# A change to a kernel

A Trainium2 kernel in Tile for eight cores. Each change is traced through the code before it is run; then its result is given, and at the end why.

## The inputs

From the reference program:

~~~python
kernel_name = 'mk_decoder_preln_d1_seqx_r2_029c3d'
~~~

The reference program's inputs, by name, type and shape, before any split over the cores:

~~~text
x: bfloat16 [4, 1024, 512]
ctx_1024: bfloat16 [4, 1024, 512]
L0_attn_Wqkv: bfloat16 [512, 1536]
L0_attn_bqkv: bfloat16 [1536]
L0_attn_Wout: bfloat16 [512, 512]
L0_attn_bout: bfloat16 [512]
L0_xattn_wq: bfloat16 [512, 512]
L0_xattn_bq: bfloat16 [512]
L0_xattn_wk: bfloat16 [512, 512]
L0_xattn_bk: bfloat16 [512]
L0_xattn_wv: bfloat16 [512, 512]
L0_xattn_bv: bfloat16 [512]
L0_xattn_wo: bfloat16 [512, 512]
L0_xattn_bo: bfloat16 [512]
L0_xattn_pos_bias: bfloat16 [1024, 1024]
L0_xattn_gamma: bfloat16 [512]
L0_xattn_beta: bfloat16 [512]
L0_xattn_w1: bfloat16 [512, 2048]
L0_xattn_b1: bfloat16 [2048]
L0_xattn_w2: bfloat16 [2048, 512]
L0_xattn_b2: bfloat16 [512]
L0_ffn_w1: bfloat16 [2048, 512]
L0_ffn_conv_w: bfloat16 [2048, 1, 3]
L0_ffn_conv_b: bfloat16 [2048]
L0_ffn_w2: bfloat16 [512, 2048]
~~~

## The kernel

This version passes the check below. Parts that the changes do not touch are left out, as marked.

~~~python
import math
import numpy as np
import concourse.tile as tile
from concourse import mybir, bass
from concourse.masks import make_identity
from concourse.libnrt import PhysicalAddress, get_dma_mask_from_physical, logical_to_physical_core_id
AF = mybir.ActivationFunctionType
ALU = mybir.AluOpType
AX = mybir.AxisListType
BF = mybir.dt.bfloat16
F16 = mybir.dt.float16
F32 = mybir.dt.float32
E = mybir.EngineType
G8 = [list(range(8))]
NH = 16
HALF = 512
EPS = 1e-5
# ... lines 18 to 32 left out
def _core_table():
# ... lines 34 to 45 left out
        t[hf, :, 162:178] = -sl * math.sqrt(32.0)
        dq, dk = (up, dn) if hf == 0 else (dn, up)
        t[hf, :, 34:98] = np.exp(-dq[:, :, None] * sl).reshape(128, 64)
        t[hf, :, 98:162] = np.exp(-dk[:, :, None] * sl).reshape(128, 64)
# ... lines 50 to 55 stand in the diff
        tag = tag or name
        return self.pool.tile(list(shape), dt, name=name, tag=tag, bufs=bufs, offset=self.AT[tag])
def weave(chains, skew):
    n = max(len(c) for c in chains) + skew * (len(chains) - 1)
    for t in range(n):
        for a, c in enumerate(chains):
            i = t - skew * a
            if 0 <= i < len(c) and c[i] is not None:
                c[i]()
def kernel(tc, ins, outs):
    with tc.manual_schedule(engines={E.PE, E.Activation, E.DVE, E.Pool}):
        _body(tc, ins, outs)
def _body(tc, ins, outs):
    import ml_dtypes
    from contextlib import ExitStack
    nc = tc.nc
    pe, dve, act, pool, sp = nc.tensor, nc.vector, nc.scalar, nc.gpsimd, nc.sync
    alib_d = nc.inline_tensor(_alibi_table().astype(ml_dtypes.bfloat16), name="alibi_tab")
    core_d = nc.inline_tensor(_core_table(), name="core_tab")
    hf_sp = sp.partition_id() % 2
    def mm(out, lhsT, rhs, start, stop, **kw):
        pe.matmul(out, lhsT=lhsT, rhs=rhs, start=start, stop=stop, skip_group_check=True, **kw)
# ... lines 78 to 81 left out
        cc.remote_dma(out, in_, remote_sem=sem, pid=tgt.pnc, routing_id=tgt.rid,
                      dma_engine_mask=get_dma_mask_from_physical(int(arm) % 128, ph))
    with ExitStack() as top:
        cp = top.enter_context(tc.sbuf_pool(name="const", bufs=1))
        rp0 = top.enter_context(tc.sbuf_pool(name="rp0", bufs=1, side="right"))
        midst = ExitStack()
        mp = midst.enter_context(tc.sbuf_pool(name="mid", bufs=1, side="right"))
        st_s = ExitStack()
# ... lines 90 to 101 stand in the diff
        for i in range(14):
            mm(wps[:, 0, :], warm[:, 0:128], warm[:], True, True)
        x_t = mp.tile([128, 4, 512], BF, name="x_t")
        xv = ins["x"][0].rearrange("(g p) d -> p g d", p=128)
        for g in range(4):
            sp.dma_start(out=x_t[:, g, :], in_=xv[:, g, :])
        wqkv = stp.tile([128, 4, 1536], BF, name="wqkv")
        wqkv_v = ins["L0_attn_Wqkv"].rearrange("(c p) n -> p c n", p=128)
        for j in (1, 0, 2):
            sp.dma_start(out=wqkv[:, :, 512 * j:512 * j + 512], in_=wqkv_v[:, :, 512 * j:512 * j + 512])
        vrow = cp.tile([60, 128], BF, name="vrow")
        o = 0
        for nm, n in (("L0_attn_bqkv", 12), ("L0_xattn_bq", 4), ("L0_xattn_bv", 4), ("L0_xattn_gamma", 4), ("L0_xattn_beta", 4), ("L0_xattn_b1", 16), ("L0_ffn_conv_b", 16)):
            act.dma_start(out=vrow[o:o + n, :], in_=ins[nm].rearrange("(j p) -> j p", p=128))
            o += n
        crow = cp.tile([16, 128, 3], BF, name="crow")
        act.dma_start(out=crow[:], in_=ins["L0_ffn_conv_w"].rearrange("(j p) o t -> j p (o t)", p=128))
        w1n = mp.tile([128, 2, 512], BF, name="w1n")
        sp.dma_start(out=w1n[:], in_=ins["L0_ffn_w1"].rearrange("(a p) d -> p a d", p=128))
        w2n = mp.tile([128, 4, 256], BF, name="w2n")
        sp.dma_start(out=w2n[:], in_=ins["L0_ffn_w2"].rearrange("(a p) d -> p a d", p=128))
        al = []
        def load_al(hp):
            t = ap_.tile([128, 2, 896], BF, name="al", bufs=4)
            src = bass.AP(alib_d[:].tensor, 1024 * 2 * hp, [[1, 128], [1024, 2], [1, 896]])
            sp.dma_start(out=t[:], in_=src)
            al.append(t)
# ... lines 129 to 131 left out
        sp.dma_start(out=ctab[:].rearrange("p (o k) -> p o k", o=1), in_=core_d[:].rearrange("h p k -> p h k")[:, bass.ds(hf_sp, 1), :])
# ... lines 133 to 135 left out
        sp.dma_start(out=wout[:], in_=ins["L0_attn_Wout"].rearrange("(c p) n -> p c n", p=128))
        pw = mp.tile([128, 4, 3, 128], BF, name="pw")
        pbv = ins["L0_xattn_pos_bias"]
        sp.dma_start(out=pw[:, 0, 0, :], in_=pbv[0:128, 384:512])
        sp.dma_start(out=pw[:, 3, 2, :], in_=pbv[384:512, 512:640])
        for a in range(4):
            lo, hi = max(a - 1, 0), min(a + 1, 3)
            sp.dma_start(out=pw[:, a, lo - a + 1:hi - a + 2, :],
                         in_=pbv[128 * a:128 * a + 128, bass.ds(hf_sp * 512 + 128 * lo, 128 * (hi - lo + 1))])
        xw = {}
        for nm in ("wk", "wq", "wv"):
            xw[nm] = mp.tile([128, 4, 512], BF, name="x_" + nm)
# ... lines 148 to 163 stand in the diff
        vpo = ap_.tile([128, 4, NH, 33], BF, name="vpo")
        dve.memset(vpo[:, :, :, 32:33], 1.0)
        vpr = ap_.tile([128, 4, NH, 33], BF, name="vpr")
        vps = ap_.tile([128, 4, NH, 33], BF, name="vps")
        ident32 = cp.tile([128, 128], F32, name="ident32")
        pool.tensor_copy(ident32[:], ident[:])
# ... lines 170 to 173 left out
        def ln_small(src, tag, nb=True):
            d = {}
            def s1():
                d["st"] = cp.tile([128, 6], F32, name="st", bufs=4)
                dve.bn_stats(d["st"][:], src())
            def s2():
# ... lines 180 to 189 stand in the diff
                    dve.scalar_tensor_tensor(d["nb"][:], d["mv"][:, 0:1], -1.0, d["rs"][:], ALU.mult, ALU.mult)
            return d, [s1, s2, s3, s4]
        xnT = stp.tile([128, 4, 512], BF, name="xnT")
        kTo = ap_.tile([128, 4, 512], BF, name="kTo")
        kTr = ap_.tile([128, 4, 512], BF, name="kTr")
        qT = ap_.tile([128, 4, 512], BF, name="qT")
        def ln1_chain(g):
            d, ch = ln_small(lambda: x_t[:, g, :], "a", nb=False)
            def norm():
                d["xn"] = stp.tile([128, 512], BF, name="xn", bufs=2)
                dve.tensor_scalar(d["xn"][:], x_t[:, g, :], d["mv"][:, 0:1], d["rs"][:], ALU.subtract, ALU.mult)
            def tp():
                pt = d["pt"] = psA.tile([128, 4, 128], BF, name="pt", tag="mm", bufs=2)
                for c in range(4):
                    pe.transpose(pt[:, c, :], d["xn"][:, 128 * c:128 * c + 128], ident[:])
            def ev():
                act.copy(xnT[:, :, 128 * g:128 * g + 128], d["pt"][:])
            return ch[:3] + [None, norm, tp, ev]
        weave([ln1_chain(g) for g in range(4)], 2)
        vcol = cp.tile([128, 60], F32, name="vcol")
        pt = psA.tile([128, 60], BF, name="ptv", tag="mm", bufs=2)
        pe.transpose(pt[:], vrow[:], ident[0:60, 0:60])
        dve.tensor_copy(vcol[:], pt[:])
        bqk, bqx, gam_c, bet_c, b1_c = vcol[:, 0:12], vcol[:, 12:16], vcol[:, 20:24], vcol[:, 24:28], vcol[:, 28:44]
        convb_c = vcol[:, 44:60]
        def proj(kind, j):
            d = {}
            def a(c0):
                def f():
                    if c0 == 0:
                        d["ps"] = psA.tile([128, 512], F32, name="ps", tag="mm", bufs=2)
                    for c in (c0, c0 + 1):
                        if kind == "v":
                            mm(d["ps"][:], xnT[:, c, 128 * j:128 * j + 128], wqkv[:, c, 1024:1536], c == 0, c == 3)
                        else:
                            o = 512 if kind == "k" else 0
                            mm(d["ps"][:], wqkv[:, c, o + 128 * j:o + 128 * j + 128], xnT[:, c, :], c == 0, c == 3)
                return f
            def e():
                if kind == "v":
                    dve.tensor_copy(vpo[:, j, :, 0:32], d["ps"][:].rearrange("p (h d) -> p h d", h=NH))
                else:
                    o, dst = (4, kTo) if kind == "k" else (0, qT)
                    if kind == "q" and j == 0:
                        act.activation(dst[:, j, :], d["ps"][:], AF.Identity, bias=bqk[:, o + j:o + j + 1])
                    else:
                        dve.tensor_scalar(dst[:, j, :], d["ps"][:], bqk[:, o + j:o + j + 1], None, ALU.add)
# ... lines 237 to 241 left out
        act.activation(junk[:], w1n[:].rearrange("p a b -> p (a b)"), AF.Abs, accum_out=wsum[:, 0:1])
        act.activation(junk[:], w2n[:].rearrange("p a b -> p (a b)"), AF.Abs, accum_out=wsum[:, 1:2])
# ... lines 244 to 248 left out
        sched = defaultdict(list)
# ... lines 250 to 261 left out
        def xch(part):
            def f():
                js = slice(2 * part, 2 * part + 2)
                outs_ = [kTr[:, js, :]] + ([vpr[:]] if part == 0 else [])
                with tc.collective(replica_groups=G8, shared_outs=outs_, sems=2, stream="kv%d" % part) as cc:
                    for arm in tc.SwitchCoreId([E.Pool]):
                        r = arm.logical % 8
                        p2p(cc, kTr[:, js, :], kTo[:, js, :], cc.sems[0], arm, r ^ 1)
                        if part == 0:
                            p2p(cc, vpr[:], vpo[:], cc.sems[1], arm, r ^ 1)
                    cc.wait_inc(cc.sems[0], 16, acquire=[kTr[:, js, :]])
                    if part == 0:
                        cc.wait_inc(cc.sems[1], 16, acquire=[vpr[:]])
# ... lines 275 to 286 left out
        def corrf(i):
            def f():
                ps = bank()
                for k in range(8):
                    mm(ps[:], noff[:], w2q[:, 4 * i + k // 2, k % 2, :], k == 0, k == 7)
                if i == 0:
                    dve.tensor_copy(corr[:], ps[:])
                else:
                    dve.tensor_tensor(corr[:], corr[:], ps[:], ALU.add)
            return f
        wst = cp.tile([128, 2], F32, name="wst")
        wd = {}
        def wq0():
            dve.tensor_reduce(wst[:], wsg[:].rearrange("p r f -> p f r"), AX.X, ALU.add)
        def wq1():
            psw = psA.tile([128, 2], F32, name="psw", tag="mm", bufs=2)
# ... lines 303 to 305 left out
        def wq2(k, part):
            def f():
                src = (w1n, w2n)[k][:].rearrange("p a b -> p (a b)")
                if part == 0:
                    wd[k] = mp.tile([128, 1024], F16, name="qt1", bufs=1)
                    dve.tensor_scalar(wd[k][:], src, winv[:, k:k + 1], 1536.0, ALU.mult, ALU.add)
                else:
                    dve.tensor_scalar(src, wd[k][:], 1536.0, -1.0, ALU.subtract, ALU.max)
                    dve.tensor_scalar(src, src, 1.0, None, ALU.min)
            return f
        def wtr(k):
            d = {}
            def a(i):
                def f():
                    if i == 0:
                        d["pt"] = psA.tile([128, 8, 128], BF, name="ptw", tag="mm", bufs=2)
                    for n in range(4 * i, 4 * i + 4):
                        src = w1n[:, n % 2, 128 * (n // 2):128 * (n // 2) + 128] if k == 0 else w2n[:, n % 4, 128 * (n // 4):128 * (n // 4) + 128]
                        pe.transpose(d["pt"][:, n, :], src, ident[:])
                return f
            def e():
                dst = w1s if k == 0 else w2s
                dve.tensor_copy(dst[:].rearrange("p a b -> p (a b)"), d["pt"][:].rearrange("p a b -> p (a b)"))
# ... lines 329 to 332 left out
                i2 = cc.remote_dma_broadcast_einops(w2q[:], w2s[:], remote_sem=cc.sems[0], repeat="R p a f -> S p R a f")
                cc.wait_inc(cc.sems[0], i1 + i2, acquire=[w1q[:], w2q[:]])
        gk = ctab[:, 98:162].rearrange("p (a h) -> p a h", a=4)
        fq = ctab[:, 34:98].rearrange("p (a h) -> p a h", a=4)
# ... lines 337 to 343 stand in the diff
        def ew1():
            for a in range(4):
                pool.tensor_tensor(pw[:, a, :, :], pw[:, a, :, :], mk[:], ALU.mult)
            pool.tensor_scalar(pw[:, 0, 0, :], pw[:, 0, 0, :], ctab[:, 0:1], None, ALU.mult)
            pool.tensor_scalar(pw[:, 3, 2, :], pw[:, 3, 2, :], ctab[:, 1:2], None, ALU.mult)
        def ew2_(a):
            def f():
                dve.tensor_reduce(wmx[:, a:a + 1], pw[:, a, :, :].rearrange("p n j -> p (n j)"), AX.X, ALU.max)
# ... lines 352 to 356 left out
        def ew3(a):
            def f():
                act.activation(pw[:, a, :, :], pw[:, a, :, :], AF.Exp, bias=wmx[:, a:a + 1])
                if a == 0:
                    pool.tensor_scalar(pw[:, 0, 0, :], pw[:, 0, 0, :], ctab[:, 0:1], None, ALU.mult)
                if a == 3:
                    pool.tensor_scalar(pw[:, 3, 2, :], pw[:, 3, 2, :], ctab[:, 1:2], None, ALU.mult)
            return f
        def ew4(a):
            d = {}
            def f():
                d["pt"] = psA.tile([128, 3, 128], BF, name="pt3", tag="mm", bufs=2)
                for n in range(3):
                    pe.transpose(d["pt"][:, n, :], pw[:, a, n, :], ident[:])
            def e():
                v = ewT[:, a, 2, :]
                dst = bass.AP(v.tensor, v.offset, [v.ap[0], [256, 3], [1, 128]])
                dve.tensor_copy(dst, d["pt"][:])
            return [f, e]
        def ew5a():
            dve.tensor_tensor(c8[:], ctab[:, 2:34].rearrange("p (a b) -> p a b", a=4), cc_t[:].unsqueeze(2).broadcast_to([128, 4, 8]), ALU.mult)
        def ew5b():
# ... lines 379 to 385 stand in the diff
        def dcvf(i):
            def f():
                dve.tensor_scalar(dcv[:, i // 3, i % 3, :], ident[:], convwf[:, i % 3, i // 3:i // 3 + 1], None, ALU.mult)
            return f
        def misc2():
            pt = psA.tile([128, 3, 16], BF, name="ptc", tag="mm", bufs=2)
            for t in range(3):
                pe.transpose(pt[:, t, :], crow[:, :, t], ident[0:16, 0:16])
            dve.tensor_copy(convwf[:], pt[:])
        def al_rev(hp, g):
            v = al[hp][:, :, 128 * g:128 * g + 512]
            (p0, p1), (h0, h1), _ = v.ap
            return bass.AP(v.tensor, v.offset + 511, [[p0, p1], [h0, h1], [-1, 512]])
        ao = mp.tile([128, 4, 512], BF, name="ao")
        aoT = mp.tile([128, 4, 512], BF, name="aoT")
# ... lines 401 to 424 left out
        def aot(c):
            d = {}
            def f():
                d["pt"] = psA.tile([128, 4, 128], BF, name="pta", tag="mm", bufs=2)
                for a in range(4):
                    pe.transpose(d["pt"][:, a, :], ao[:, a, 128 * c:128 * c + 128], ident[:])
            def e():
                dve.tensor_scalar(aoT[:, c, :], d["pt"][:].rearrange("p a t -> p (a t)"), vcol[:, 8 + c:9 + c], None, ALU.add)
            return [f, e]
        def pv(i):
            hp, sd, g = steps[i]
            if g == 0:
                accs[hp, sd] = psA.tile([128, 4, 2, 33], F32, name="acc%d" % sd, bufs=1)
# ... lines 438 to 441 left out
            if g == 3:
# ... lines 443 to 445 left out
                else:
# ... lines 447 to 449 left out
                    dve.tensor_tensor(os_[:], os_[:], tmp[:], ALU.add)
                    rc = ap_.tile([128, 4, 2], F32, name="rc", bufs=2)
                    dve.reciprocal(rc[:], os_[:, :, :, 32])
                    dve.tensor_tensor(ao[:, :, 64 * hp:64 * hp + 64].rearrange("p a (r d) -> p a r d", r=2), os_[:, :, :, 0:32],
# ... lines 454 to 464 left out
        def g_b():
            with nc.allow_low_precision("one term"):
                dve.tensor_reduce(bones[:], ident[:].rearrange("p (b j) -> p b j", b=4), AX.X, ALU.add)
        def g_sq(k, c):
            def f():
                src = (qT, kTo, kTr)[k]
                sqs[k, c] = ap_.tile([128, 512], BF, name="sqs", bufs=2)
                t = sqs[k, c]
                pool.tensor_tensor(t[:], src[:, c, :], src[:, c, :], ALU.mult)
            return f
        def g_fd(k, c):
            def f():
                t = sqs[k, c]
                dve.tensor_tensor(t[:, 0:256], t[:, 0:256], t[:, 256:512], ALU.max)
                sqf[k, c] = ap_.tile([128, 128], BF, name="sqf", bufs=4)
                dve.tensor_tensor(sqf[k, c][:], t[:, 0:128], t[:, 128:256], ALU.max)
            return f
        def g_mm(k, c):
            def f():
                ps = psA.tile([4, 128], F32, name="psg", tag="mm", bufs=2)
                mm(ps[:], bones[:], sqf[k, c][:], True, True)
                dve.tensor_reduce(gm_[:, k, c:c + 1], ps[:], AX.X, ALU.max)
            return f
        def g_v():
# ... lines 489 to 494 left out
            dve.tensor_reduce(gd["s"][:], b[:], AX.X, ALU.add)
        def g_w():
            ps = psA.tile([1, 1], F32, name="psv", tag="mm", bufs=2)
            mm(ps[:], onesf[0:4, 0:1], gd["s"][:], True, True)
            dve.tensor_scalar(vi[:], ps[:], 16.0, None, ALU.add)
        at(20, g_b)
        for a in range(4):
            at(27 + 2 * a, lambda a=a: pool.tensor_tensor(x_t[:, a, :], x_t[:, a, :], bo_b[:, 0, :], ALU.add))
# ... lines 503 to 509 left out
        def exact_attention():
# ... lines 511 to 513 left out
            dve.tensor_tensor(sh[:], ctab[:, 0:1], ctab[:, 1:2], ALU.subtract)
            dve.tensor_scalar(sh[:], sh[:], 512.0, None, ALU.mult)
            dist = ap_.tile([128, 2, 512], F16, name="xdist", tag="pm", bufs=4)
            with tc.For_i(0, 4, 1) as a:
                dve.tensor_copy(dist[:, 0, :], base[:])
                dve.tensor_scalar(dist[:, 1, :], base[:], sh[:], None, ALU.add)
                for sd in range(2):
                    dve.scalar_tensor_tensor(dist[:, sd, :], dist[:, sd, :], -1.0, dist[:, sd, :], ALU.mult, ALU.max)
                dve.tensor_scalar(base[:], base[:], 128.0, None, ALU.add)
                with tc.For_i(0, 4, 1) as j:
# ... lines 524 to 533 left out
                    for h in range(4):
                        rr = 32 * h
                        sc = [psA.tile([128, 512], F32, name="xsc", tag="mm", bufs=2) for _ in range(2)]
                        th = [ap_.tile([128, 512], F32, name="xt", tag="pr", bufs=5) for _ in range(2)]
# ... lines 538 to 540 left out
                        for sd in range(2):
                            dve.scalar_tensor_tensor(th[sd][:], dist[:, sd, :], slj[:, h:h + 1], sc[sd][:], ALU.mult, ALU.add)
                            dve.tensor_reduce(m_[:, sd:sd + 1], th[sd][:], AX.X, ALU.max)
# ... lines 544 to 546 left out
                        for sd in range(2):
                            act.activation(p_[:, 4 * sd:4 * sd + 4, :].rearrange("p n k -> p (n k)"), th[sd][:], AF.Exp, bias=m_[:, 2:3], scale=isq)
                        pt = psA.tile([128, 8, 128], BF, name="xpt", tag="acc0", bufs=1)
                        for n in range(8):
                            pe.transpose(pt[:, n, :], p_[:, n, :], ident[:])
                        pT = ap_.tile([128, 8, 128], BF, name="xpT", tag="pr", bufs=5)
                        dve.tensor_copy(pT[:], pt[:])
                        acc = psA.tile([128, 33], F32, name="xacc", tag="acc1", bufs=1)
# ... lines 555 to 559 left out
                    dve.tensor_copy(ao[:, bass.ds(a, 1), bass.ds(j * 128, 128)], aoj[:].rearrange("p (o d) -> p o d", o=1))
# ... lines 561 to 564 left out
        for i, (hp, sd, g) in enumerate(steps):
            j, r0 = hp // 2, 2 * (hp % 2)
            kk = (kTo, kTr)[sd]
            sc = psA.tile([128, 2, 512], F32, name="sc", bufs=2)
# ... lines 569 to 572 left out
            act.activation(pr[:], sc[:], AF.Exp, scale=isq)
            for f in sched.pop(i, ()):
# ... lines 575 to 583 left out
            if i == 10:
                st_s.close()
            if i >= LAG:
                pv(i - LAG)
        ops = {}
        def mpre(i):
            for k in (2 * i, 2 * i + 1):
                ps = ops[k] = psA.tile([128, 512], F32, name="ops%d" % k)
                mm(ps[:], ident[:], x_t[:, k, :], True, False)
# ... lines 593 to 595 left out
                mpre(i - len(steps) + 2)
        viol = nc.values_load(vi[0:1, 0:1], min_val=0, max_val=16)
        with tc.If(viol > 0, preferred_fallthrough_block=True):
            exact_attention()
# ... lines 600 to 608 stand in the diff
        bp = af_s.enter_context(tc.sbuf_pool(name="aft", bufs=1, reuse_waits="tile"))
        x1 = late.tile([128, 4, 512], F32, name="x1")
        x2 = late.tile([128, 4, 512], F32, name="x2")
        xqT = late.tile([128, 4, 512], BF, name="xqT")
        wo = wp.tile([128, 4, 512], BF, name="wo")
        sp.dma_start(out=wo[:], in_=ins["L0_xattn_wo"].rearrange("(c p) n -> p c n", p=128))
        w1 = wp.tile([128, 4, 2048], BF, name="w1")
        sp.dma_start(out=w1[:], in_=ins["L0_xattn_w1"].rearrange("(c p) n -> p c n", p=128))
        emN = wp.tile([128, 4, 512], BF, name="emN")
        embT = mp.tile([128, 4, 512], BF, name="embT")
        def op_chain(a):
            ts = slice(128 * a, 128 * a + 128)
            d = {}
            d["ps"] = ops[a]
            e, ch = ln_small(lambda: d["ps"][:], "b")
            def m0():
                for c in range(4):
                    mm(d["ps"][:], aoT[:, c, ts], wout[:, c, :], False, c == 3)
            def cpx():
                act.copy(x1[:, a, :], d["ps"][:])
            def norm():
                e["xn"] = bp.tile([128, 512], BF, name="xnb", bufs=2)
                act.activation(e["xn"][:], d["ps"][:], AF.Identity, bias=e["nb"][:], scale=e["rs"][:])
            def em():
                dve.tensor_tensor(emN[:, a, :], e["xn"][:], ctxt[:, a, :], ALU.add)
            def tp():
                e["pt"] = bank((128, 4, 128), BF)
                for c in range(4):
# ... lines 637 to 662 stand in the diff
            cc.wait_inc(cc.sems[0], 16, acquire=[kmr[:]])
        sg = bp.tile([128, 4, 512], BF, name="sg")
        bqh = cp.tile([128, 4], F32, name="bqh")
        dve.tensor_scalar(bqh[:], bqx, 0.5, None, ALU.mult)
        oneh = bp.tile([128, 4, 4], BF, name="oneh")
        dve.memset(oneh[:], 0.0)
        for b in range(4):
            dve.memset(oneh[:, b, b:b + 1], 1.0)
# ... lines 671 to 677 stand in the diff
                mm(ps[:], xw["wq"][:, c, 128 * m:128 * m + 128], embT[:, c, :], c == 0, c == 3)
            act.activation(sg[:, m, :], ps[:], AF.Tanh, bias=bqh[:, m:m + 1], scale=0.5)
            dve.tensor_scalar(sg[:, m, :], sg[:, m, :], 0.5, 0.5, ALU.mult, ALU.add)
        BO = (0, 3, 1, 2)
        pvs = {}
        for b in BO:
            ps = pvs[b] = bank()
            for c in range(4):
                mm(ps[:], embT[:, c, 128 * b:128 * b + 128], xw["wv"][:, c, :], c == 0, False)
            mm(ps[:], ones_row[:], rows[:, 1, :], False, True)
        km = cp.tile([128, 4], F32, name="km")
        dve.tensor_tensor(km[:], kmx[:], kmr[:], ALU.max)
        dve.tensor_scalar(km[:], km[:], -1.0, None, ALU.mult)
        ekT = bp.tile([128, 4, 512], BF, name="ekT")
        for m in range(4):
            act.activation(ekT[:, m, :], kps[m][:], AF.Exp, bias=km[:, m:m + 1])
        spb = None
        pte = {}
        for b in BO:
            pte[b] = bank((128, 4, 128), BF)
            for m in range(4):
                pe.transpose(pte[b][:, m, :], ekT[:, m, 128 * b:128 * b + 128], ident[:])
            src = pte[b][:].rearrange("p m t -> p (m t)")
            act.copy(xe[:, b, 1, :], src)
# ... lines 702 to 710 left out
        spb = [bank((4, 512)) for _ in range(2)]
        for i, b in enumerate(BO):
            for k in range(2):
                mm(spb[k][:], oneh[:, b, :], xe[:, b, k, :], i == 0, i == 3)
        act.copy(s8[0:4, 0, :], spb[0][:])
        act.copy(s8[0:4, 1, :], spb[1][:])
        with tc.collective(replica_groups=G8, shared_outs=[s8[4:8, :, :]], sems=1, stream="s3b") as cc:
            for arm in tc.SwitchCoreId([E.Pool]):
                r = arm.logical % 8
                p2p(cc, s8[4:8, :, :], s8[0:4, :, :], cc.sems[0], arm, r ^ 1)
            cc.wait_inc(cc.sems[0], 16, acquire=[s8[4:8, :, :]])
        for a in range(4):
            pool.tensor_tensor(emN[:, a, :], emN[:, a, :], bo_b[:, 1, :], ALU.add)
        for a in range(4):
            pool.tensor_tensor(x1[:, a, :], x1[:, a, :], gb_b[:, 1, :], ALU.add)
        nd = {}
        for k in (1, 0):
            for m in range(4):
                ps = nd[m, k] = bank()
                ms = slice(128 * m, 128 * m + 128)
# ... lines 731 to 733 left out
        yT = bp.tile([128, 4, 512], BF, name="yT")
# ... lines 735 to 737 left out
        for k in (1, 0):
            for m in range(4):
                ps = nd[m, k]
                ms = slice(128 * m, 128 * m + 128)
                mm(ps[:, 0:128], xh[:, 0, k, ms], ewT[:, 0, 2, :], False, False)
                mm(ps[:, 384:512], xh[:, 1, k, ms], ewT[:, 5, 0, :], False, False)
                mm(ps[:], s8[:, k, ms], cf8[:], False, True)
                if k == 1:
                    rds[m] = bp.tile([128, 512], F32, name="rd%d" % m)
                    act.activation(rds[m][:], ps[:], AF.Ln)
                    if m == 3:
                        for n in range(4):
                            rdb[n] = ekT[:, n, :]
                            act.activation(rdb[n], rds[n][:], AF.Exp, scale=-1.0)
                else:
                    tns[m] = bp.tile([128, 512], BF, name="tn%d" % m)
                    dve.tensor_tensor(tns[m][:], ps[:], sg[:, m, :], ALU.mult)
                    if m > 1:
                        yTf(m - 2)
        yTf(2)
        yTf(3)
# ... lines 759 to 765 stand in the diff
            d = {}
            e, ch = ln_small(lambda: d["ps"][:], "c")
            def m0():
                ps = d["ps"] = bank()
                for c in range(4):
                    mm(ps[:], yT[:, c, ts], wo[:, c, :], c == 0, False)
                mm(ps[:], ident[:], emN[:, a, :], False, True)
            def norm():
                e["zn"] = wp.tile([128, 512], BF, name="zn", bufs=4)
# ... lines 775 to 795 stand in the diff
        fp1 = ff_s.enter_context(tc.sbuf_pool(name="ff1", bufs=1, reuse_waits="tile"))
        w2 = fp1.tile([128, 16, 512], BF, name="w2")
        sp.dma_start(out=w2[:], in_=ins["L0_xattn_w2"].rearrange("(c p) n -> p c n", p=128))
        h1T = fp1.tile([128, 16, 512], BF, name="h1T")
        for h in range(2):
            hs_ = slice(256 * h, 256 * h + 256)
            for m2 in range(8):
                if h == 0 and m2 in (4, 5):
                    for f in woc[m2 - 2][1]:
                        f()
                ps = bank()
                for k in range(2):
                    m = 2 * m2 + k
                    for c in range(4):
                        mm(ps[:, 256 * k:256 * k + 256], w1[:, c, 128 * m:128 * m + 128], aT[:, c, hs_], k == 0 and c == 0, c == 3)
# ... lines 811 to 813 left out
                act.activation(h1T[:, m, hs_], ps[:, 0:256], AF.Relu, bias=b1_c[:, m:m + 1])
                dve.tensor_scalar(h1T[:, m + 1, hs_], ps[:, 256:512], b1_c[:, m + 1:m + 2], 0.0, ALU.add, ALU.max)
        hpq = {}
        s1536 = cp.tile([128, 1], F32, name="s1536")
        dve.memset(s1536[:], 1536.0)
        def sm1(nm, n=1):
            return cp.tile([128, n], F32, name=nm, bufs=4)
        def f1_chain(a):
            ts = slice(128 * a, 128 * a + 128)
            d = {}
            e, ch = ln_small(lambda: d["ps"][:], "d", nb=False)
            e2, ch2 = ln_small(lambda: x2[:, a, :], "e", nb=False)
            def m0():
                ps = d["ps"] = bank()
                for c in range(16):
                    mm(ps[:], h1T[:, c, ts], w2[:, c, :], c == 0, False)
                mm(ps[:], ones_row[:], rows[:, 0, :], False, False)
                for c in range(4):
                    mm(ps[:, 128 * c:128 * c + 128], aT[:, c, ts], ident[:], False, c == 3)
            def gm():
                d["t1"] = fp1.tile([128, 512], BF, name="t1d", bufs=2)
# ... lines 835 to 856 stand in the diff
            def sc2_():
# ... lines 858 to 864 stand in the diff
            def sc4_():
                d["b"] = sm1("sb")
                dve.tensor_scalar(d["b"][:], d["nm"][:], d["s"][:], 1536.0, ALU.mult, ALU.add)
            def q1():
                d["q16"] = fp1.tile([128, 512], F16, name="q16", bufs=3)
                act.activation(d["q16"][:], x2[:, a, :], AF.Identity, bias=d["b"][:], scale=d["s"][:])
            def q2():
                d["xq"] = fp1.tile([128, 512], BF, name="xq", bufs=4)
# ... lines 873 to 884 stand in the diff
        weave([chs[a][0] + ([None] * (3 * SK + 2 - a * SK - len(chs[a][0])) + chs[a][1] if a < 2 else []) for a in range(4)], SK)
        def w1q_l(c, m):
            return w1q[:, c, m // 2, 128 * (m % 2):128 * (m % 2) + 128]
        fq_s = ExitStack()
        fp0 = fq_s.enter_context(tc.sbuf_pool(name="ffnh", bufs=1, reuse_waits="tile", side="right"))
        hs = fp0.tile([128, 16, 514], BF, name="hs")
        def hmm(h, m0, m1):
            hs_ = slice(256 * h, 256 * h + 256)
            for m2 in range(m0, m1):
                ps = bank()
                for k in range(2):
                    m = 2 * m2 + k
                    for c in range(4):
                        mm(ps[:, 256 * k:256 * k + 256], w1q_l(c, m), xqT[:, c, hs_], k == 0 and c == 0, c == 3)
                dst = hs[:, 2 * m2:2 * m2 + 2, 1 + 256 * h:257 + 256 * h]
                src = ps[:].rearrange("p (k t) -> p k t", k=2)
                if m2 % 2:
                    dve.tensor_scalar(dst, src, wmean[:, 0:1], None, ALU.mult)
                else:
                    act.activation(dst, src, AF.Copy, scale=wmean[:, 0:1])
# ... lines 905 to 912 left out
        dve.tensor_copy(edge[:, 0, :], xqT[:, :, 0])
        dve.tensor_copy(edge[:, 1, :], xqT[:, :, 511])
# ... lines 915 to 923 left out
        def halo():
            dve.tensor_copy(hal[:], halr[:].rearrange("p s c -> p c s"))
            psh = bank((128, 16, 2))
# ... lines 927 to 934 left out
        ff_s.close()
        wst_.close()
        fp = top.enter_context(tc.sbuf_pool(name="ffn", bufs=1, reuse_waits="tile"))
# ... lines 938 to 940 left out
        def conv(h):
            d = D[h] = {}
            hs_ = slice(256 * h, 256 * h + 256)
            st = []
            def mmf(m2):
                def f():
                    ps = bank((128, 2, 256))
                    for k in range(2):
                        m = 2 * m2 + k
                        for t in range(3):
                            mm(ps[:, k, :], dcv[:, m, t, :], hs[:, m, 256 * h + t:256 * h + t + 256], k == 0 and t == 0, t == 2)
                    for k in range(2):
                        m = 2 * m2 + k
                        act.activation(slT[:, m, hs_], ps[:, k, :], AF.Silu, bias=convb_c[:, m:m + 1])
                return f
            def red(i):
                def f():
                    mx = fp.tile([128, 256], BF, name="mx", bufs=3)
                    dve.tensor_reduce(mx[:], slT[:, 4 * i:4 * i + 4, hs_].rearrange("p m t -> p t m"), AX.X, ALU.max, apply_absolute_value=True)
                    if i:
                        mn = fp.tile([128, 256], BF, name="mn", bufs=2)
                        dve.tensor_tensor(mn[:], d["mx"][:], mx[:], ALU.max)
                        mx = mn
                    d["mx"] = mx
                return f
            for m2 in range(8):
                st.append(mmf(m2))
                if m2 % 2:
                    st.append(red(m2 // 2))
            return st
        def scale1(h):
            d = D[h]
            pt = bank((128, 2, 128), BF)
            for n in range(2):
                pe.transpose(pt[:, n, :], d["mx"][:, 128 * n:128 * n + 128], ident[:])
            am = sm1("amf", 2)
            dve.tensor_reduce(am[:], pt[:], AX.X, ALU.max)
            iv = sm1("ivf", 2)
            dve.tensor_scalar(iv[:], am[:], 1e-5, 1.0 / 127.0, ALU.max, ALU.mult)
            sc1 = sm1("scf", 2)
            dve.reciprocal(sc1[:], iv[:])
# ... lines 982 to 984 left out
            osc = d["osc"] = sm1("osc", 2)
            dve.tensor_scalar(osc[:], iv[:], wmean[:, 1:2], None, ALU.mult)
        def scale2(h):
            d = D[h]
            pb_ = bank((128, 256))
# ... lines 990 to 997 left out
        def qadd(h, m2):
            d = D[h]
            act.activation(d["q"][:, 2 * m2:2 * m2 + 2, :], d["t", m2][:], AF.Identity, bias=s1536[:])
        def zz(h, n):
            a = 2 * h + n
            dve.scalar_tensor_tensor(x2[:, a, :], corr[:], D[h]["osc"][:, n:n + 1], x2[:, a, :], ALU.mult, ALU.add)
        def out_mm(h, n, m0=0, m1=16, cs=slice(0, 512)):
            d = D[h]
            if m0 == 0:
                d["o", n, cs.start] = bank((128, cs.stop - cs.start))
            for m in range(m0, m1):
                mm(d["o", n, cs.start][:], d["q"][:, m, 128 * n:128 * n + 128], w2q[:, m // 2, m % 2, cs], m == 0, m == 15)
        def out_(h, n, cs=slice(0, 512)):
# ... lines 1011 to 1014 left out
            dve.scalar_tensor_tensor(ot[:], d["o", n, cs.start][:], d["osc"][:, n:n + 1], x2[:, a, cs], ALU.mult, ALU.add)
            for arm in tc.SwitchCoreId([E.Pool, E.SP]):
                r = arm.logical % 8
                if r == 0:
# ... lines 1019 to 1021 left out
                    sp.dma_start(out=outf[:, 0, a, cs], in_=ot[:])
# ... lines 1023 to 1031 left out
        with tc.collective(replica_groups=G8, shared_outs=[og[:]], sems=5, stream="o") as cc_o:
            c1 = conv(1)
# ... lines 1034 to 1082 left out
~~~

## The check

Each version is built for the chip and then run in the instruction-level simulator with its race detector on. The run must end, and the outputs must be finite and agree with the reference within bounds. A version can fail by a data race, a semaphore race, a deadlock, NaN or inf, wrong values, a read of memory that it has not written, or a refusal by the build. The simulator fills memory that was never written with NaN and refuses most reads of bytes that still belong to an earlier tile. Tile gives a tile its slot at its first write; tiles of one tag take their slots in the order in which the code first writes them, while other ready work may be reordered; a deadlock over slots is found when the kernel is built.

## Change 1, to the kernel above

~~~diff
--- before.py
+++ after.py
@@ -50,6 +50,7 @@
     return t
 class _Banks:
     AT = {"sc": 0, "acc0": 8192, "acc1": 10240, "mm": 12288, "ops0": 0, "ops1": 2048, "ops2": 4096, "ops3": 6144}
+    AT.update({"b%d" % i: 2048 * i for i in range(8)})
     def __init__(self, pool):
         self.pool = pool
     def tile(self, shape, dt, name, tag=None, bufs=1):
@@ -90,12 +91,9 @@
         stp = st_s.enter_context(tc.sbuf_pool(name="start", bufs=1, side="right"))
         pa = ExitStack()
         ap_ = pa.enter_context(tc.sbuf_pool(name="attn", bufs=1))
-        psa = ExitStack()
-        psA = _Banks(psa.enter_context(tc.psum_pool(name="psA", bufs=1)))
+        psA = _Banks(top.enter_context(tc.psum_pool(name="psA", bufs=1)))
         ident = cp.tile([128, 128], BF, name="ident")
         make_identity(nc, ident[:])
-        nhalf = cp.tile([128, 1], F32, name="nhalf")
-        pool.memset(nhalf[:], -0.5)
         warm = cp.tile([128, 512], BF, name="warm")
         dve.memset(warm[:].bitcast(F32), 0.0)
         wps = psA.tile([128, 2, 512], F32, name="wps", tag="sc", bufs=2)
@@ -148,16 +146,17 @@
             sp.dma_start(out=xw[nm][:], in_=ins["L0_xattn_" + nm].rearrange("(c p) n -> p c n", p=128))
         ctxt = mp.tile([128, 4, 512], BF, name="ctxt")
         sp.dma_start(out=ctxt[:], in_=ins["ctx_1024"][0].rearrange("(g p) d -> p g d", p=128))
-        rows = cp.tile([1, 2, 512], BF, name="rows")
+        rows = cp.tile([128, 2, 512], BF, name="rows")
+        pool.memset(rows[:], 0.0)
         for k, nm in enumerate(("L0_xattn_b2", "L0_xattn_bv")):
-            sp.dma_start(out=rows[:, k, :], in_=ins[nm].rearrange("(o n) -> o n", o=1))
+            sp.dma_start(out=rows[0:1, k, :], in_=ins[nm].rearrange("(o n) -> o n", o=1))
         bo_b = cp.tile([128, 2, 512], BF, name="bo_b")
         for k in range(2):
             sp.dma_start(out=bo_b[:, k, :], in_=ins[("L0_attn_bout", "L0_xattn_bo")[k]].rearrange("(o n) -> o n", o=1).broadcast_to([128, 512]))
         gb_b = cp.tile([128, 2, 512], BF, name="gb_b")
         for k, nm in enumerate(("gamma", "beta")):
             sp.dma_start(out=gb_b[:, k, :], in_=ins["L0_xattn_" + nm].rearrange("(o n) -> o n", o=1).broadcast_to([128, 512]))
-        ones_row = cp.tile([1, 128], BF, name="ones_row")
+        ones_row = cp.tile([128, 128], BF, name="ones_row")
         dve.memset(ones_row[:], 1.0)
         onesf = cp.tile([128, 128], F32, name="onesf")
         dve.memset(onesf[:], 1.0)
@@ -180,10 +179,8 @@
                 d["mv"] = cp.tile([128, 2], F32, name="mv", bufs=4)
                 dve.bn_aggr(d["mv"][:], d["st"][:])
             def s3():
-                d["ve"] = cp.tile([128, 1], F32, name="ve", bufs=4)
-                dve.tensor_scalar(d["ve"][:], d["mv"][:, 1:2], EPS, None, ALU.add)
                 d["rs"] = cp.tile([128, 1], F32, name="rs", bufs=4)
-                pool.tensor_tensor(d["rs"][:], d["ve"][:], nhalf[:], ALU.pow)
+                pool.tensor_scalar(d["rs"][:], d["mv"][:, 1:2], EPS, -0.5, ALU.add, ALU.pow)
             def s4():
                 if nb:
                     d["nb"] = cp.tile([128, 1], F32, name="nb", bufs=4)
@@ -337,7 +334,8 @@
         def vsc(g):
             pool.tensor_tensor(vps[:, g, :, :], vpr[:, g, :, :], gk[:, g, :].unsqueeze(2).broadcast_to([128, NH, 33]), ALU.mult)
         ewT = cp.tile([128, 6, 3, 128], BF, name="ewT")
-        cf8 = cp.tile([8, 512], BF, name="cf8")
+        cf8 = cp.tile([128, 512], BF, name="cf8")
+        pool.memset(cf8[:], 0.0)
         wmx = cp.tile([128, 4], F32, name="wmx")
         cc_t = cp.tile([128, 4], F32, name="cc_t")
         c8 = cp.tile([128, 4, 8], BF, name="c8")
@@ -379,7 +377,7 @@
             pt = psA.tile([8, 4, 128], BF, name="pt4", tag="mm", bufs=2)
             for a in range(4):
                 pe.transpose(pt[:, a, :], c8[:, a, :], ident[:])
-            dve.tensor_copy(cf8[:], pt[:].rearrange("p a t -> p (a t)"))
+            dve.tensor_copy(cf8[0:8, :], pt[:].rearrange("p a t -> p (a t)"))
         ew5 = [ew5a, ew5b]
         convwf = cp.tile([128, 3, 16], F32, name="convwf")
         dcv = cp.tile([128, 16, 3, 128], BF, name="dcv")
@@ -600,9 +598,11 @@
         sched.clear()
         pa.close()
         late = top.enter_context(tc.sbuf_pool(name="late", bufs=1, reuse_waits="tile"))
-        bk = [psA, 2]
+        bk = [4]
         def bank(shape=(128, 512), dt=F32):
-            return bk[0].tile(list(shape), dt, name="mmb", tag="mm", bufs=bk[1])
+            i = bk[0] % 8
+            bk[0] += 1
+            return psA.tile(list(shape), dt, name="mmb", tag="b%d" % i)
         wst_ = ExitStack()
         wp = wst_.enter_context(tc.sbuf_pool(name="wp", bufs=1, reuse_waits="tile"))
         af_s = ExitStack()
@@ -637,26 +637,29 @@
                     pe.transpose(e["pt"][:, c, :], emN[:, a, 128 * c:128 * c + 128], ident[:])
             def ev():
                 act.copy(embT[:, :, ts], e["pt"][:])
-            return [m0, lambda: (cpx(), ch[0]()), ch[1], ch[2], ch[3], norm, em, tp, ev]
+            return [m0, lambda: (cpx(), ch[0]()), ch[1], ch[2], ch[3], norm, em], [tp, ev]
         opc = [op_chain(a) for a in range(4)]
-        pt3 = bank((128, 4, 128), BF)
+        pt3 = [bank((128, 2, 128), BF) for _ in range(2)]
         for a in range(4):
-            pe.transpose(pt3[:, a, :], ao[:, a, 384:512], ident[:])
-        act.activation(aoT[:, 3, 0:256], pt3[:, 0:2, :].rearrange("p a t -> p (a t)"), AF.Identity, bias=vcol[:, 11:12])
-        dve.tensor_scalar(aoT[:, 3, 256:512], pt3[:, 2:4, :].rearrange("p a t -> p (a t)"), vcol[:, 11:12], None, ALU.add)
-        weave(opc + [[None, corrf(0)]], 1)
-        psa.close()
-        bk[:] = [top.enter_context(tc.psum_pool(name="psB", bufs=1, reuse_waits="tile")), 8]
+            pe.transpose(pt3[a // 2][:, a % 2, :], ao[:, a, 384:512], ident[:])
+        act.activation(aoT[:, 3, 0:256], pt3[0][:].rearrange("p a t -> p (a t)"), AF.Identity, bias=vcol[:, 11:12])
+        dve.tensor_scalar(aoT[:, 3, 256:512], pt3[1][:].rearrange("p a t -> p (a t)"), vcol[:, 11:12], None, ALU.add)
+        kps = []
+        def kmm(h):
+            def f():
+                hs_ = slice(256 * h, 256 * h + 256)
+                for m in range(4):
+                    if h == 0:
+                        kps.append(bank())
+                    for c in range(4):
+                        mm(kps[m][:, hs_], xw["wk"][:, c, 128 * m:128 * m + 128], embT[:, c, hs_], h == 0 and c == 0, c == 3)
+                    if h == 1:
+                        dve.tensor_reduce(kmx[:, m:m + 1], kps[m][:], AX.X, ALU.max)
+            return f
         kmx = cp.tile([128, 4], F32, name="kmx")
+        weave([opc[a][0] + [None] * (3 if a > 1 else 0) + opc[a][1] for a in range(4)] + [[None, corrf(0)], [None] * 6 + [kmm(0)]], 1)
         kmr = cp.tile([128, 4], F32, name="kmr")
-        kps = [bank() for m in range(4)]
-        for h in range(2):
-            hs_ = slice(256 * h, 256 * h + 256)
-            for m in range(4):
-                for c in range(4):
-                    mm(kps[m][:, hs_], xw["wk"][:, c, 128 * m:128 * m + 128], embT[:, c, hs_], h == 0 and c == 0, c == 3)
-                if h == 1:
-                    dve.tensor_reduce(kmx[:, m:m + 1], kps[m][:], AX.X, ALU.max)
+        kmm(1)()
         with tc.collective(replica_groups=G8, shared_outs=[kmr[:]], sems=1, stream="s2") as cc:
             for arm in tc.SwitchCoreId([E.Pool]):
                 p2p(cc, kmr[:], kmx[:], cc.sems[0], arm, (arm.logical % 8) ^ 1)
@@ -671,7 +674,8 @@
         xe = bp.tile([128, 4, 2, 512], BF, name="xe")
         xh = bp.tile([128, 2, 2, 512], BF, name="xh")
         pool.memset(xh[:], 0.0)
-        s8 = bp.tile([8, 2, 512], BF, name="s8")
+        s8 = bp.tile([128, 2, 512], BF, name="s8")
+        pool.memset(s8[:], 0.0)
         for m in range(4):
             ps = bank()
             for c in range(4):
@@ -759,7 +763,7 @@
         aT = wp.tile([128, 4, 512], BF, name="aT")
         def half_t(src, pt, a):
             for c in range(4):
-                pe.transpose(pt[:, c, 128 * (a % 2):128 * (a % 2) + 128], src[:, 128 * c:128 * c + 128], ident[:])
+                pe.transpose(pt[c // 2][:, c % 2, 128 * (a % 2):128 * (a % 2) + 128], src[:, 128 * c:128 * c + 128], ident[:])
         hp_ = {}
         def wo_chain(a):
             ts = slice(128 * a, 128 * a + 128)
@@ -775,21 +779,21 @@
                 act.activation(e["zn"][:], d["ps"][:], AF.Identity, bias=e["nb"][:], scale=e["rs"][:])
             def tp():
                 if a % 2 == 0:
-                    hp_[a // 2] = bank((128, 4, 256), BF)
+                    hp_[a // 2] = [bank((128, 2, 256), BF) for _ in range(2)]
                 half_t(e["zn"], hp_[a // 2], a)
             def ev():
                 if a % 2 == 1:
                     pt = hp_[a // 2]
                     for c in range(4):
                         dst = aT[:, c, 256 * (a // 2):256 * (a // 2) + 256]
-                        if c % 2 == 0:
-                            dve.tensor_scalar(dst, pt[:, c, :], gam_c[:, c:c + 1], bet_c[:, c:c + 1], ALU.mult, ALU.add)
+                        if c < 2:
+                            dve.tensor_scalar(dst, pt[0][:, c, :], gam_c[:, c:c + 1], bet_c[:, c:c + 1], ALU.mult, ALU.add)
                         else:
-                            act.activation(dst, pt[:, c, :], AF.Identity, bias=bet_c[:, c:c + 1], scale=gam_c[:, c:c + 1])
-            return [m0, ch[0], ch[1], ch[2], ch[3], norm], [tp, ev]
+                            act.activation(dst, pt[1][:, c - 2, :], AF.Identity, bias=bet_c[:, c:c + 1], scale=gam_c[:, c:c + 1])
+            return [m0, ch[0], ch[1], ch[2], None, None, ch[3], norm], [tp, ev]
         woc = [wo_chain(a) for a in range(4)]
         corrf(1)()
-        weave([woc[0][0] + [None] * 7 + woc[0][1], woc[1][0] + [None] * 4 + woc[1][1], woc[2][0], woc[3][0]], 4)
+        weave([woc[0][0] + [None] * 5 + woc[0][1], woc[1][0] + [None] * 2 + woc[1][1], woc[2][0], woc[3][0]], 4)
         af_s.close()
         midst.close()
         ff_s = ExitStack()
@@ -835,22 +839,15 @@
                 dve.scalar_tensor_tensor(d["t1"][:], d["ps"][:], e["mv"][:, 0:1], gb_b[:, 0, :], ALU.subtract, ALU.mult)
             def ad():
                 dve.scalar_tensor_tensor(x2[:, a, :], d["t1"][:], e["rs"][:], x1[:, a, :], ALU.mult, ALU.add)
-            def mx1():
-                d["mx"] = sm1("mx", 2)
-                junk2 = fp1.tile([128, 512], BF, name="junk2", bufs=2)
-                dve.tensor_scalar(junk2[:], x2[:, a, :], 1.0, -3.0e38, ALU.mult, ALU.max, accum_out=d["mx"][:, 0:1])
-            def mx2():
-                junk2 = fp1.tile([128, 512], BF, name="junk2", bufs=2)
-                dve.tensor_scalar(junk2[:], x2[:, a, :], 1.0, 3.0e38, ALU.mult, ALU.min, accum_out=d["mx"][:, 1:2])
-            def dd():
-                t = d["dd"] = sm1("dd", 2)
-                dve.tensor_scalar(t[:], d["mx"][:], e2["mv"][:, 0:1], None, ALU.subtract)
+            def nm():
                 d["nm"] = sm1("smn")
                 dve.tensor_scalar(d["nm"][:], e2["mv"][:, 0:1], -1.0, None, ALU.mult)
+            def ab():
+                d["ab"] = fp1.tile([128, 512], F32, name="abx", bufs=2)
+                act.activation(d["ab"][:], x2[:, a, :], AF.Abs, bias=d["nm"][:])
             def amx():
-                t = d["dd"]
                 d["am"] = sm1("am")
-                dve.scalar_tensor_tensor(d["am"][:], t[:, 1:2], -1.0, t[:, 0:1], ALU.mult, ALU.max)
+                dve.tensor_reduce(d["am"][:], d["ab"][:], AX.X, ALU.max)
             def sc1_():
                 d["t"] = sm1("ivt")
                 dve.tensor_scalar(d["t"][:], d["am"][:], e2["rs"][:], 1e-5, ALU.mult, ALU.max)
@@ -858,7 +855,7 @@
                 d["r"] = sm1("ivr")
                 dve.reciprocal(d["r"][:], d["t"][:])
                 d["iv"] = sm1("iv")
-                dve.tensor_scalar(d["iv"][:], d["t"][:], 1.0 / 127.0, None, ALU.mult)
+                pool.tensor_scalar(d["iv"][:], d["t"][:], 1.0 / 127.0, None, ALU.mult)
             def sc3_():
                 d["s"] = sm1("sq")
                 dve.scalar_tensor_tensor(d["s"][:], d["r"][:], 127.0, e2["rs"][:], ALU.mult, ALU.mult)
@@ -873,12 +870,13 @@
                 dve.tensor_scalar(d["xq"][:], d["q16"][:], 1536.0, d["iv"][:], ALU.subtract, ALU.mult)
             def tp():
                 if a % 2 == 0:
-                    hpq[a // 2] = bank((128, 4, 256), BF)
+                    hpq[a // 2] = [bank((128, 2, 256), BF) for _ in range(2)]
                 half_t(d["xq"], hpq[a // 2], a)
             def ev():
                 if a % 2 == 1:
-                    act.copy(xqT[:, :, 256 * (a // 2):256 * (a // 2) + 256], hpq[a // 2][:])
-            c1 = [m0, ch[0], ch[1], ch[2], gm, ad, ch2[0], mx1, lambda: (ch2[1](), ch2[2]()), mx2, dd, amx, sc1_, sc2_, sc3_, sc4_, q1, q2]
+                    for i, f in ((0, act.copy), (1, dve.tensor_copy)):
+                        f(xqT[:, 2 * i:2 * i + 2, 256 * (a // 2):256 * (a // 2) + 256], hpq[a // 2][i][:])
+            c1 = [m0, ch[0], ch[1], ch[2], gm, ad, ch2[0], ch2[1], lambda: (nm(), ch2[2]()), ab, None, amx, sc1_, sc2_, sc3_, sc4_, q1, q2]
             return c1, [tp, ev]
         chs = [f1_chain(a) for a in range(4)]
         SK = 12
~~~

### Trace

Step 1. Hunks, in the diff's order.
- `_Banks.AT` gains tags `b0`..`b7` at PSUM offsets 0, 2048, ..., 14336.
- `psA` moves into `top` and is never closed before the end; `nhalf` goes.
- `rows` and `ones_row` grow to 128 partitions, with `pool.memset(rows[:], 0.0)`.
- `s3` becomes one Pool `tensor_scalar` (add, pow).
- `cf8` grows to 128 partitions with a memset, and the copy goes to `cf8[0:8, :]`.
- `bank()` becomes a counter from 4, modulo 8, each value having its own tag with `bufs=1`.
- `op_chain` is split, `pt3` becomes two tiles, `psB` goes, and the `kps` work becomes `kmm(0)` inside the weave and `kmm(1)` after it.
- `s8` grows to 128 partitions with a memset.
- `half_t`, `hp_` and `hpq` use two banks; the `woc` gaps change.
- `mx1`, `mx2` and `dd` give way to `nm`, `ab` and a reduce; one scale moves to Pool; `xqT` is evacuated by two engines.

Step 2. `nhalf`, `rows`, `ones_row`. The only printed reader of `nhalf` was `s3`, which now uses an immediate. The Pool instruction reads `d["mv"]` and writes `d["rs"]`, both SBUF, so Pool's lack of PSUM access does not matter. For `rows`, the memset writes all partitions and the DMA then overwrites row 0, so Tile orders the pair. The product `ones_row.T @ rows[:, k, :]` sums row 0 and 127 zero rows: the same value as before. It closes at `pool.memset(rows[:], 0.0)`.

Step 3. `cf8` and `s8`. Does `mm(ps[:], s8[:, k, ms], cf8[:], False, True)` read unwritten rows? Rows 8 to 127 of both are zeroed by memsets, rows 0 to 7 of `cf8` come from `pt4`, rows 0 to 3 of `s8` from two `act.copy` and rows 4 to 7 from the peer. Zero times zero adds nothing. The local memset is named before the collective whose `shared_outs` is `s8[4:8, :, :]`; how the builder orders a peer's write after it is not printed.

Step 4. The banks. `i = bk[0] % 8` with `bk = [4]`, then plus one per call. Each tag `b<i>` has one slot, so a second tile of that tag needs the first one's release, and a release depends on every accessor of the tile, later ones included.
Calls are counted up to the gate loop. `pt3` takes counts 4 and 5: `b4`, `b5`. These lie on acc0 and acc1, whose users end earlier. Then the weave, skew 1. Chain a runs item i at t = i + a. `opc[a][0]` has seven items, 0 to 6.
- Chain 4, `[None, corrf(0)]`: t = 4 + 1 = 5, count 6, `b6`.
- Chain 0, `tp` at index 7: t = 7, count 7, `b7`.
- Chain 1, `tp` at index 7: t = 8, count 8, `b0`.
- Chain 5, `kmm(0)` at index 6: t = 11, counts 9 to 12: `kps[0..3]` = `b1`, `b2`, `b3`, `b4`.
- Chain 2, three Nones, `tp` at index 10: t = 12, count 13, `b5`.
- Chain 3, `tp` at index 10: t = 13, count 14, `b6`.
`n` is 12 + 5 = 17, so every item runs. Eleven calls leave the counter at 15.

Step 5. Do these reuse the `ops` banks too early? `b0` at t = 8 covers `ops0`, last read by `norm` of chain 0 at t = 5. `b1`, `b2`, `b3` at t = 11 cover `ops1..3`, whose `norm` runs at t = 6, 7, 8. `b4` covers `pt3[0]`, read before the weave; `b5` and `b6` cover `pt3[1]` and the `corrf` bank, already read. No wait points forward here. `kmm(0)` reads `embT[:, c, 0:256]`, written by `ev` at t = 8 and 9, so that input is ready as well.

Step 6. `kmm(1)` uses the same `kps` tiles and calls no `bank()`. Its first matmul on columns 256 to 511 has start False, but the bank's bits were cleared by the start at h 0, c 0, so it overwrites, as the Trainium skill's PSUM page gives for `first_mm`. The values are right.

Step 7. The gate loop, `for m in range(4): ps = bank()`. The text between `kmm(1)()` and this loop is printed whole (the s2 collective, `sg`, `bqh`, `oneh`, `xe`, `xh`, `s8`) and has no `bank()` call. The counts run:
- m = 0: 15, `b7`, last used by chain 0's `pt`, read at t = 8. Free.
- m = 1: 16, `b0`, chain 1's `pt`, read at t = 9. Free.
- m = 2: 17, `b1`. That slot belongs to `kps[0]`.
- m = 3: 18, `b2`, that of `kps[1]`.
Is `kps[0]` finished by then? Its reduce in `kmm(1)` is earlier, but `act.activation(ekT[:, m, :], kps[m][:], AF.Exp, bias=km[:, m:m + 1])` stands after the gate loop and after the `pvs` loop. So `kps[0]` is live.

Step 8. Can the wait be met? The engines PE, Activation, DVE and Pool are under `manual_schedule`, so each keeps the written order. The m = 2 gate matmul on PE needs the release of `kps[0]`, which needs the Exp on ScalarE. On ScalarE, `AF.Tanh` of m = 2 is written before that Exp, and it reads the m = 2 matmul's output. So matmul waits for Exp, Exp stands behind Tanh, Tanh waits for matmul: a cycle. `km` gives a second one, since it is computed on DVE behind the m = 2 `sg` scaling.
The old code had one tag with eight slots: four for `kps`, and the gate banks came back before `pvs` needed any, which holds when any free slot is taken. The fixed ring removes that freedom. `pvs` would also claim counts 19 and 20, `b3` and `b4`, those of `kps[2]` and `kps[3]`, again before Exp.

Step 9. The later places, briefly. Split `hp_` and `hpq` write `pt[c // 2][:, c % 2, ...]` and read `pt[1][:, c - 2, :]`, which match. The `woc` chains: lengths 8 + 5 and 8 + 2 keep the starts 13 and 10, as 6 + 7 and 6 + 4 did. `ab` writes |x - mean| through `bias=d["nm"]`, and `nm` runs one slot before it, after `ch2[1]`. The max of the absolute values equals the old `amx`. The Pool scale of `d["t"]` is SBUF to SBUF. `abx` adds 4 KiB per partition and `junk2` gave back 2 KiB; the total cannot be formed from the printed lines.

Step 10. Weighing. The cycle on `b1` is there on every schedule, because the four engines are held to the written order and the counts come wholly from printed lines. It is met when the slots are assigned, before any value is computed. Nothing found earlier fails. The forecast is a deadlock over slots, reported by the build.

Verdict before the run: it deadlocks (chance of passing: 5 in 100).

### Result

The version was refused by the build.

~~~text
AssertionError: tensor_scalar on nc.gpsimd: op0=add and op1=pow must each be one of bypass, add, subtract, mult, max, min, is_equal, is_gt, is_ge, is_le, is_lt, the Pool engine's TENSOR_SCALAR op set (neuron-cc: NCC_IXCG966 "Instruction engine check failed (Pool)"; a bit-vector op pair is a Vector-engine-only form there, NCC_IBIR766). not_equal and the bit-vector ops run on nc.vector.tensor_scalar; divide, pow, mod and abs_max on neither engine's tensor_scalar
~~~

## Trying a fix

The build refuses a `tensor_scalar` on `nc.gpsimd` with op0 add and op1 pow: pow is outside Pool's TENSOR_SCALAR op set. The only printed line with that pair is the new `s3`. The kernel before the change had pow in a Pool `tensor_tensor` against `nhalf`, which passed. Step 2 checked memories, not ops. A repair can bring that form back; the EPS add, a permitted op, can stay on Pool. No other printed Pool `tensor_scalar` uses pow. The refusal hides the cycle of steps 7 and 8, so it is mended too: the gate tiles must avoid `b1` to `b4` until Exp, and the `pvs` tiles are kept off them as well. Counts become 15, 16, 21, 22 and 23, 24, 29, 30, all on `b7`, `b0`, `b5`, `b6`; `pte` takes 33 to 36, `b1` to `b4`.

~~~diff
--- before.py
+++ after.py
@@ -95,4 +95,6 @@
         ident = cp.tile([128, 128], BF, name="ident")
         make_identity(nc, ident[:])
+        nhalf = cp.tile([128, 1], F32, name="nhalf")
+        pool.memset(nhalf[:], -0.5)
         warm = cp.tile([128, 512], BF, name="warm")
         dve.memset(warm[:].bitcast(F32), 0.0)
@@ -181,5 +183,7 @@
             def s3():
                 d["rs"] = cp.tile([128, 1], F32, name="rs", bufs=4)
-                pool.tensor_scalar(d["rs"][:], d["mv"][:, 1:2], EPS, -0.5, ALU.add, ALU.pow)
+                d["ve"] = cp.tile([128, 1], F32, name="ve", bufs=4)
+                pool.tensor_scalar(d["ve"][:], d["mv"][:, 1:2], EPS, None, ALU.add)
+                pool.tensor_tensor(d["rs"][:], d["ve"][:], nhalf[:], ALU.pow)
             def s4():
                 if nb:
@@ -683,7 +687,9 @@
             act.activation(sg[:, m, :], ps[:], AF.Tanh, bias=bqh[:, m:m + 1], scale=0.5)
             dve.tensor_scalar(sg[:, m, :], sg[:, m, :], 0.5, 0.5, ALU.mult, ALU.add)
+            bk[0] += 4 * (m == 1)
         BO = (0, 3, 1, 2)
         pvs = {}
         for b in BO:
+            bk[0] += 4 * (b == BO[2])
             ps = pvs[b] = bank()
             for c in range(4):
@@ -698,4 +704,5 @@
         spb = None
         pte = {}
+        bk[0] += 2
         for b in BO:
             pte[b] = bank((128, 4, 128), BF)
~~~

Pool then gets only add and the earlier pow form, and no gate or `pvs` tile waits for a live `kps`. Each `pte` bank follows an Exp that its transposes need anyway. `spb` starts at 37, and the eight `nd` banks at 39 to 46 meet only finished tiles. The risks are `bank()` calls in left-out lines near the end, where a long-lived output tile could meet the ring, and the larger `abx`. A pass is somewhat likelier than not. Chance of passing: 60 in 100.

The patched version passed the check.

The run confirms that with both mends the build accepts the kernel and its outputs agree; the patched version was not run on a chip. The patch cures the refusal. It gives up the fused `s3` and the removal of `nhalf`, but keeps the `EPS` add off DVE. The three bank skips were not tested alone, so the run does not prove them needed. The forecast's counts from 34 on assume that lines 702 to 710, some of which may lie inside the `pte` loop, call no `bank()`; those of `nd` assume the same of lines 731 to 733.

## Why change 1 failed

The rule comes from the message: both ops of a Pool `tensor_scalar` have to be in its list, whatever memory the operands lie in. It is met at the first `s3` traced, in `ln1_chain`, before any `bank()` call. Before the change, a DVE add and a Pool `tensor_tensor` did the work, a kind that this rule does not cover. For the banks, overlapping tiles placed by offset wait for the last use of the tile written earlier; with eight slots under one tag, the gate tiles had not needed the slots of `kps`.

On a chip. The build refuses this version, so no program exists and nothing reaches a chip.

The trace in hindsight. Step 2 went wrong. It noted that the operands of the new Pool instruction lie in SBUF and went on, as if a legal memory made a legal instruction. It did not ask whether `ALU.pow` may be an op of a Pool `tensor_scalar`. The printed code offered a hint, though no proof: the passing kernel spent a DVE add, a constant tile and a `tensor_tensor` where a fused form would be shorter.

Steps 7 and 8 found a second fault, the cycle on `b1`, and the counts 15 to 18 recount correctly. No run shows it, because the build stopped earlier and no version was run with the refusal mended and the ring left alone. The patched version passes without that reuse, which fits the finding but does not prove it.

Step 10's claim that nothing found earlier fails was false. The forecast of a refused build came true, but for another reason than the one it gave.

To carry over. When a change moves an operation into an instruction of another form or onto another engine, check each ALU op against what that engine accepts for that instruction kind, not just where the operands lie.
